# A change to a kernel

A Trainium2 kernel in Tile for eight cores. Each change is traced through the code before it is run; then its result is given, and at the end why.

## The inputs

From the reference program:

~~~python
kernel_name = 'mk_flamingo_gated_d1_seqx_r8_c1f298'
~~~

The reference program's inputs, by name, type and shape, before any split over the cores:

~~~text
x: bfloat16 [32, 64, 256]
ctx_2048: bfloat16 [32, 64, 256]
g_xattn: bfloat16 [1]
g_ffn: bfloat16 [1]
L0_xattn_Wq: bfloat16 [256, 256]
L0_xattn_bq: bfloat16 [256]
L0_xattn_Wkv: bfloat16 [256, 512]
L0_xattn_bkv: bfloat16 [512]
L0_xattn_Wp: bfloat16 [256, 256]
L0_xattn_bp: bfloat16 [256]
L0_ffn_router_weight: bfloat16 [8, 256]
L0_ffn_gate_up_proj: bfloat16 [8, 352, 256]
L0_ffn_down_proj: bfloat16 [8, 256, 176]
L0_ffn_sh_gate_w: bfloat16 [704, 256]
L0_ffn_sh_up_w: bfloat16 [704, 256]
L0_ffn_sh_down_w: bfloat16 [256, 704]
L0_ffn_shared_gate_w: bfloat16 [1, 256]
~~~

## The kernel

This version passes the check below.

~~~python
import numpy as np
import concourse.bass as bass
from concourse import mybir
from concourse.kernels.custom_comms.mesh import tile_mesh_allgather_device, tile_mesh_alltoall_device
AF = mybir.ActivationFunctionType
ALU = mybir.AluOpType
AX = mybir.AxisListType
ENG = mybir.EngineType
F32 = mybir.dt.float32
F16 = mybir.dt.float16
BF = mybir.dt.bfloat16
GROUPS = [list(range(8))]
CORE = ("core_a", "core_b", "hbm")
MAGIC = 12582912.0
NT = 16
LEAD = 7
def input_shard_spec():
    return {
        "L0_xattn_Wq": (None, CORE),
        "L0_xattn_bq": (CORE,),
    }
def kernel(tc, ins, outs):
    nc = tc.nc
    x = ins["x"][:, :, :].rearrange("b s d -> (b s) d")
    ctx = ins["ctx_2048"][:, :, :].rearrange("b s d -> (b s) d")
    out = outs[0][:, :, :].rearrange("b s d -> (b s) d")
    Wq, bq = ins["L0_xattn_Wq"], ins["L0_xattn_bq"]
    Wkv, bkv = ins["L0_xattn_Wkv"], ins["L0_xattn_bkv"]
    Wp, bp = ins["L0_xattn_Wp"], ins["L0_xattn_bp"]
    rw, gup, dwn = ins["L0_ffn_router_weight"], ins["L0_ffn_gate_up_proj"], ins["L0_ffn_down_proj"]
    sg, su, sd = ins["L0_ffn_sh_gate_w"], ins["L0_ffn_sh_up_w"], ins["L0_ffn_sh_down_w"]
    sgw = ins["L0_ffn_shared_gate_w"]
    pid = nc.partition_id()
    cst_np = np.zeros((128, 257), np.float32)
    cst_np[:, 0:128] = np.eye(128)
    for h in range(2):
        for d in range(16):
            cst_np[h * 16 + d, 128 + h * 32 + d] = 1.0
    cst_np[64:, 256] = 255.0
    cst_d = nc.inline_tensor(cst_np, name="cst_c")
    ind_np = np.zeros((9, 2176), np.float16)
    for f in range(2112):
        ind_np[min(f // 176, 8), f] = 1.0
    ind_d = nc.inline_tensor(ind_np, name="ind_c")
    dd = nc.dram_tensor("down_cols", [256, 2176], BF)
    with (
        tc.sbuf_pool(name="const", bufs=1) as cp,
        tc.sbuf_pool(name="work", bufs=2) as wp,
        tc.sbuf_pool(name="epool", bufs=11) as ep,
        tc.psum_pool(name="ps1", bufs=2) as ps1,
        tc.psum_pool(name="ps2", bufs=3) as ps2,
        tc.psum_pool(name="ps3", bufs=1) as ps3,
    ):
        ctxT = cp.tile([128, 2, 2048], BF, name="ctxT")
        xT = cp.tile([128, 2, 2048], BF, name="xT")
        sqT = cp.tile([128, 2, 2048], BF, name="sqT")
        wkv = cp.tile([128, 2, 64], BF, name="wkv")
        bkv_s = cp.tile([128, 64], BF, name="bkv_s")
        wq = cp.tile([128, 2, 32], BF, name="wq")
        cst = cp.tile([128, 257], F32, name="cst")
        bqb = cp.tile([128, 32], BF, name="bqb")
        gts = cp.tile([128, 2], BF, name="gts")
        bpb = cp.tile([128, 256], BF, name="bpb")
        wps = cp.tile([128, 2, 256], BF, name="wps")
        rws = cp.tile([9, 256], BF, name="rws")
        xown = cp.tile([128, 2, 256], BF, name="xown")
        wgT = cp.tile([128, 2, 2112], BF, name="wgT")
        wuT = cp.tile([128, 2, 2112], BF, name="wuT")
        dT = cp.tile([128, 17, 256], BF, name="dT")
        ind = cp.tile([9, 17, 128], F16, name="ind")
        ident = cst[:, 0:128]
        nc.vector.memset(bkv_s[:], 0.0)
        def tr(eng, dst, src, r0, r1):
            eng.dma_start_transpose(out=dst[:, :, r0:r1], in_=src[r0:r1, :])
        tbl = cp.tile([1, 1], F32, name="tbl")
        nc.vector.memset(tbl[:], 0.0)
        xh = cp.tile([128, 2, 256], BF, name="xh")
        tr(nc.sync, ctxT, ctx, 0, 512)
        with nc.allow_non_contiguous_dma(reason="column slices of the kv weights"):
            for p in range(2):
                nc.scalar.dma_start(
                    out=wkv[:, :, p * 32 : p * 32 + 32],
                    in_=Wkv[:, bass.ds(pid * 32 + p * 256, 32)].rearrange("(k p) n -> p k n", p=128),
                )
            nc.scalar.dma_start(
                out=bkv_s[0:1, :],
                in_=bkv[:].rearrange("(p n) -> p n", p=2)[:, bass.ds(pid * 32, 32)].unsqueeze(0),
            )
        nc.scalar.activation(tbl[:], tbl[:], AF.Sqrt)
        nc.gpsimd.dma_start(out=wq[:], in_=Wq[:, :].rearrange("(k p) n -> p k n", p=128))
        nc.gpsimd.dma_start(out=xh[:], in_=x[0:256, :].rearrange("(t p) d -> p t d", p=128))
        nc.gpsimd.dma_start(out=cst[:], in_=cst_d[:, :])
        nc.gpsimd.dma_start(out=bqb[:], in_=bq[:].partition_broadcast(128))
        tr(nc.sync, xT, x, 0, 256)
        tr(nc.sync, ctxT, ctx, 512, 1024)
        tr(nc.sync, ctxT, ctx, 1024, 1536)
        tr(nc.sync, ctxT, ctx, 1536, 2048)
        tr(nc.sync, xT, x, 256, 1024)
        tr(nc.sync, xT, x, 1024, 2048)
        nc.sync.dma_start(out=gts[:, 0:1], in_=ins["g_xattn"][:].partition_broadcast(128))
        nc.sync.dma_start(out=gts[:, 1:2], in_=ins["g_ffn"][:].partition_broadcast(128))
        nc.sync.dma_start(out=rws[0:8, :], in_=rw[:, :])
        nc.sync.dma_start(out=rws[8:9, :], in_=sgw[:, :])
        nc.sync.dma_start(out=ind[:], in_=ind_d[:, :].rearrange("e (c r) -> e c r", r=128))
        nc.sync.dma_start(out=bpb[:], in_=bp[:].partition_broadcast(128))
        nc.sync.dma_start(out=wps[:], in_=Wp[:, :].rearrange("(k p) n -> p k n", p=128))
        for g in range(2):
            nc.sync.dma_start(out=xown[:, g, :], in_=x[bass.ds(pid * 128 + g * 1024, 128), :])
        nc.sync.dma_start(
            out=dd[:, 0:1408].rearrange("h (e i) -> h e i", e=8), in_=dwn[:, :, :].rearrange("e h i -> h e i")
        )
        nc.sync.dma_start(out=dd[:, 1408:2112], in_=sd[:, :])
        nc.sync.dma_start(out=dd[:, 2112:2176], in_=sd[:, 0:64])
        for e in range(8):
            nc.sync.dma_start_transpose(out=wgT[:, :, e * 176 : (e + 1) * 176], in_=gup[e, 0:176, :])
            nc.sync.dma_start_transpose(out=wuT[:, :, e * 176 : (e + 1) * 176], in_=gup[e, 176:352, :])
        nc.sync.dma_start_transpose(out=wgT[:, :, 1408:2112], in_=sg[:, :])
        nc.sync.dma_start_transpose(out=wuT[:, :, 1408:2112], in_=su[:, :])
        nc.sync.dma_start_transpose(out=dT[:], in_=dd[:, :])
        zer = cp.tile([128, 512], BF, name="zer")
        nc.vector.memset(zer[:], 0.0)
        sel0 = cp.tile([128, 128], BF, name="sel0")
        nc.vector.memset(sel0[:], 0.0)
        nc.vector.memset(sel0[0:1, :], 1.0)
        ones32 = cp.tile([32, 128], F32, name="ones32")
        nc.vector.memset(ones32[:], 1.0)
        o256 = cp.tile([128, 128], BF, name="o256")
        nc.vector.memset(o256[:], 1.0 / 256.0)
        k1024 = cp.tile([128, 1], F16, name="k1024")
        nc.vector.memset(k1024[:], 1024.0)
        one16 = cp.tile([128, 1], BF, name="one16")
        nc.vector.memset(one16[:], 1.0 / 256.0)
        mhalf = cp.tile([128, NT], F32, name="mhalf")
        nc.vector.memset(mhalf[:], -0.5)
        Kn = cp.tile([128, NT, 2, 64], BF, name="Kn")
        Qn = cp.tile([128, NT, 2, 64], BF, name="Qn")
        nc.gpsimd.memset(Kn[:, :, :, 50:64], 0.0)
        nc.gpsimd.memset(Kn[:, :, :, 48:50], 1.0)
        nc.gpsimd.memset(Qn[:, :, :, 48:64], 0.0)
        Vst = cp.tile([128, NT, 128], F16, name="Vst")
        nc.gpsimd.memset(Vst[:, :, 64:128], 1.0)
        for h in range(2):
            nc.gpsimd.memset(Vst[:, :, h * 32 + 16 : h * 32 + 32], 0.0)
        identb = cp.tile([128, 128], BF, name="identb")
        bq4 = cp.tile([128, 32], F32, name="bq4")
        wc = cp.tile([128, 2, 32], F32, name="wc")
        wch = cp.tile([128, 2, 2, 33], BF, name="wch")
        cms = cp.tile([128, 32], F32, name="cms")
        nc.vector.memset(wch[:, 0, :, 32:33], 1.0 / 256.0)
        nc.vector.memset(wch[:, 1, :, 32:33], 0.0)
        KT = cp.tile([128, 2048], BF, name="KT")
        ks = cp.tile([128, NT, 64], F32, name="ks")
        rs = cp.tile([128, NT], F32, name="rs")
        qs = cp.tile([128, NT, 34], F32, name="qs")
        QT1 = cp.tile([128, 2048], BF, name="QT1")
        QT2 = cp.tile([128, 2048], BF, name="QT2")
        svc = cp.tile([128, 2], F32, name="svc")
        vof = cp.tile([128, 1], F32, name="vof")
        tg = cp.tile([128, 2], F32, name="tg")
        rwT = cp.tile([128, 2, 9], F32, name="rwT")
        osend = [cp.tile([128, 8, 18], F32, name=f"osend{g}") for g in range(2)]
        orecv = [cp.tile([128, 8, 18], F32, name=f"orecv{g}") for g in range(2)]
        def quant(src, dst, n, order, name, te):
            sh = [128, n, 2, 16]
            lo_at, hi2_at = (16, 32) if order == "k" else (32, 16)
            am, sc, ri = (cp.tile([128, n, 2], F32, name=f"{v}{name}") for v in ("am", "sc", "ri"))
            qi, qh = (cp.tile(sh, F32, name=f"{v}{name}") for v in ("qi", "qh"))
            nc.vector.tensor_reduce(am[:], src, AX.X, ALU.max, apply_absolute_value=True)
            yield
            nc.vector.tensor_scalar(sc[:], am[:], 1.0 / 127.0, 1e-8, ALU.mult, ALU.max)
            yield
            nc.vector.reciprocal(ri[:], sc[:])
            yield
            te.tensor_tensor(qi[:], src, ri[:].unsqueeze(3).to_broadcast(sh), ALU.mult)
            yield
            nc.vector.tensor_scalar(qi[:], qi[:], MAGIC, MAGIC + 127.0, ALU.add, ALU.min)
            yield
            nc.vector.tensor_scalar(qi[:], qi[:], MAGIC - 127.0, MAGIC, ALU.max, ALU.subtract)
            yield
            hi = dst[:, :, :, 0:16]
            scb = sc[:].unsqueeze(3).to_broadcast(sh)
            if te is nc.vector:
                nc.vector.tensor_tensor(hi, qi[:], scb, ALU.mult)
            te.tensor_tensor(qh[:], qi[:], scb, ALU.mult)
            yield
            if te is not nc.vector:
                nc.scalar.copy(hi, qh[:])
                yield
            te.tensor_tensor(dst[:, :, :, lo_at : lo_at + 16], qh[:], hi, ALU.subtract)
            nc.scalar.copy(dst[:, :, :, hi2_at : hi2_at + 16], hi)
            yield
        def run(*gens, steps=None):
            gens = list(gens)
            n = 0
            while gens and (steps is None or n < steps):
                for g in list(gens):
                    try:
                        next(g)
                    except StopIteration:
                        gens.remove(g)
                n += 1
        V = {}
        def k_proj(q):
            pool, tag = (ps1, "s1") if q < 2 else (ps2, "s2")
            kv = pool.tile([128, 4, 64], F32, tag=tag, name="kvp")
            for j in range(4):
                t = q * 4 + j
                for k in range(2):
                    nc.tensor.matmul(
                        kv[:, j, :], ctxT[:, k, t * 128 : (t + 1) * 128], wkv[:, k, :], start=(k == 0), stop=False
                    )
                nc.tensor.matmul(kv[:, j, :], sel0[:], bkv_s[:], start=False, stop=True)
            nc.scalar.copy(ks[:, q * 4 : q * 4 + 4, :], kv[:])
        def k_quant(q):
            src = ks[:, q * 4 : q * 4 + 4, 0:32].rearrange("p t (h d) -> p t h d", h=2)
            return quant(src, Kn[:, q * 4 : q * 4 + 4, :, :], 4, "k", f"k{q}", nc.vector)
        def k_trans(q):
            tp = ps2.tile([128, 512], BF, tag="s2", name="ktp")
            for j in range(4):
                nc.tensor.transpose(
                    tp[:, j * 128 : (j + 1) * 128], Kn[:, q * 4 + j, :, :].rearrange("p h c -> p (h c)"), identb[:]
                )
            nc.scalar.copy(KT[:, q * 512 : (q + 1) * 512], tp[:])
        def squares(t0, n):
            c = slice(t0 * 128, (t0 + n) * 128)
            if t0 == 2:
                nc.gpsimd.tensor_tensor(sqT[:, :, c], xT[:, :, c], xT[:, :, c], ALU.mult)
            else:
                nc.scalar.activation(sqT[:, :, c], xT[:, :, c], AF.Square)
        def q_proj(t0, n):
            qp = ps2.tile([128, n, 34], F32, tag="s2", name="qp")
            for j in range(n):
                c = slice((t0 + j) * 128, (t0 + j + 1) * 128)
                for k in range(2):
                    for s in range(2):
                        nc.tensor.matmul(
                            qp[:, j, 0:33],
                            xT[:, k, c],
                            wch[:, s, k, :],
                            start=(k == 0 and s == 0),
                            stop=(k == 1 and s == 1),
                        )
            for j in range(n):
                c = slice((t0 + j) * 128, (t0 + j + 1) * 128)
                for k in range(2):
                    nc.tensor.matmul(qp[:, j, 33:34], sqT[:, k, c], one16[:], start=(k == 0), stop=(k == 1))
            nc.scalar.copy(qs[:, t0 : t0 + n, :], qp[:])
        def q_norm(t0, n):
            te = nc.gpsimd
            sl = slice(t0, t0 + n)
            m2 = cp.tile([128, n], F32, name=f"m2{t0}")
            v = cp.tile([128, n], F32, name=f"v{t0}")
            mean = qs[:, sl, 32]
            te.tensor_tensor(m2[:], mean, mean, ALU.mult)
            te.tensor_tensor(v[:], qs[:, sl, 33], m2[:], ALU.subtract)
            te.tensor_scalar(v[:], v[:], 0.0, 1e-5, ALU.max, ALU.add)
            nc.scalar.activation(m2[:], v[:], AF.Sqrt)
            yield
            nc.vector.reciprocal(rs[:, sl], m2[:])
            q = cp.tile([128, n, 32], F32, name=f"qn{t0}")
            te.tensor_tensor(q[:], qs[:, sl, 0:32], rs[:, sl].unsqueeze(2).to_broadcast([128, n, 32]), ALU.mult)
            te.tensor_tensor(q[:], q[:], bq4[:].unsqueeze(1).to_broadcast([128, n, 32]), ALU.add)
            yield
            src = q[:].rearrange("p t (h d) -> p t h d", h=2)
            yield from quant(src, Qn[:, sl, :, :], n, "q", f"q{t0}", te)
        def q_stats():
            st = cp.tile([128, 2, 6], F32, name="qst")
            mv = cp.tile([128, 2, 2], F32, name="qmv")
            nc.vector.bn_stats(st[:, 0, :], xh[:, 0, :])
            yield
            nc.vector.bn_stats(st[:, 1, :], xh[:, 1, :])
            yield
            for j in range(2):
                nc.vector.bn_aggr(mv[:, j, :], st[:, j, :])
            yield
            ve = cp.tile([128, 2], F32, name="qve")
            nc.vector.tensor_scalar(ve[:], mv[:, :, 1], 1e-5, None, ALU.add)
            nc.gpsimd.tensor_tensor(rs[:, 0:2], ve[:], mhalf[:, 0:2], ALU.pow)
            yield
        def q_weights(cm):
            nc.vector.tensor_copy(cms[:], cm[:])
            yield
            nc.vector.tensor_tensor(wc[:], wq[:], cms[:].unsqueeze(1).to_broadcast([128, 2, 32]), ALU.subtract)
            yield
            nc.vector.tensor_scalar(wc[:], wc[:], 0.25, None, ALU.mult)
            yield
            nc.vector.tensor_copy(wch[:, 0, :, 0:32], wc[:])
            yield
            nc.vector.tensor_tensor(wch[:, 1, :, 0:32], wc[:], wch[:, 0, :, 0:32], ALU.subtract)
            yield
        def q_first():
            qp = ps2.tile([128, 2, 32], F32, tag="s2", name="qp0")
            for j in range(2):
                c = slice(j * 128, (j + 1) * 128)
                for k in range(2):
                    for w in range(2):
                        nc.tensor.matmul(
                            qp[:, j, :],
                            xT[:, k, c],
                            wch[:, w, k, 0:32],
                            start=(k == 0 and w == 0),
                            stop=(k == 1 and w == 1),
                        )
            q = cp.tile([128, 2, 32], F32, name="qn0")
            V["q0"] = (qp, q)
        def q_first_quant():
            qp, q = V["q0"]
            for j in range(2):
                nc.vector.scalar_tensor_tensor(q[:, j, :], qp[:, j, :], rs[:, j : j + 1], bq4[:], ALU.mult, ALU.add)
            yield
            src = q[:].rearrange("p t (h d) -> p t h d", h=2)
            yield from quant(src, Qn[:, 0:2, :, :], 2, "q", "q0", nc.vector)
        def q_trans(t0, n):
            tp = ps2.tile([128, n * 128], BF, tag="s2", name="qtp")
            for j in range(n):
                nc.tensor.transpose(
                    tp[:, j * 128 : (j + 1) * 128], Qn[:, t0 + j, :, :].rearrange("p h c -> p (h c)"), identb[:]
                )
            nc.scalar.copy(QT1[:, t0 * 128 : (t0 + n) * 128], tp[:])
        def v_scale(part):
            if part == 0:
                V["vam"] = vam = cp.tile([128, 32], F32, name="vam")
                nc.vector.tensor_reduce(
                    vam[:], ks[:, :, 32:64].rearrange("p t c -> p c t"), AX.X, ALU.max, apply_absolute_value=True
                )
                return
            vam = V["vam"]
            vp = ps3.tile([128, 512], F32, tag="acc", name="vp")
            nc.tensor.transpose(vp[0:32, 0:128], vam[:], ident)
            V["vp"] = vp
        def v_bcast(part):
            if part == 1:
                vp2 = ps3.tile([128, 512], F32, tag="acc", name="vp2")
                nc.tensor.matmul(vp2[:, 0:32], ones32[:], V["dg"][:], start=True, stop=True)
                nc.tensor.matmul(vp2[:, 32:33], cst[0:32, 128:256], V["sv"][:], start=True, stop=True)
                V["rvb"] = rvb = cp.tile([128, 33], F32, name="rvb")
                nc.scalar.copy(rvb[:], vp2[:, 0:33])
                return
            V["sv"] = sv = cp.tile([32, 1], F32, name="sv")
            nc.vector.tensor_reduce(sv[:], V["vp"][0:32, 0:128], AX.X, ALU.max)
            nc.vector.tensor_scalar(sv[:], sv[:], 1.0 / 127.0, 1e-8, ALU.mult, ALU.max)
            rv = cp.tile([32, 1], F32, name="rv")
            nc.vector.reciprocal(rv[:], sv[:])
            dg = cp.tile([32, 32], F32, name="dg")
            nc.vector.tensor_scalar(dg[:], cst[0:32, 0:32], rv[:], None, ALU.mult)
            V["dg"] = dg
        def v_scaled():
            rvb = V["rvb"]
            vq = cp.tile([128, NT, 32], F32, name="vq")
            nc.gpsimd.tensor_tensor(
                vq[:], ks[:, :, 32:64], rvb[:, 0:32].unsqueeze(1).to_broadcast([128, NT, 32]), ALU.mult
            )
            nc.gpsimd.tensor_tensor(svc[:, 0:1], rvb[:, 32:33], cst[:, 256:257], ALU.add)
            nc.gpsimd.tensor_scalar(svc[:, 1:2], rvb[:, 32:33], -1.0, 0.0, ALU.mult, ALU.add)
            V["vq"] = vq
        def v_round():
            vq = V["vq"]
            nc.vector.tensor_scalar(vq[:], vq[:], MAGIC, MAGIC + 127.0, ALU.add, ALU.min)
            for h in range(2):
                nc.vector.tensor_scalar(
                    Vst[:, :, h * 32 : h * 32 + 16],
                    vq[:, :, h * 16 : h * 16 + 16],
                    MAGIC - 127.0,
                    MAGIC,
                    ALU.max,
                    ALU.subtract,
                )
        def v_sum():
            vsp = ps3.tile([128, 512], F32, tag="acc", name="vsp")
            for t in range(NT):
                nc.tensor.matmul(vsp[:, 0:1], Vst[:, t, :], k1024[:], start=(t == 0), stop=(t == NT - 1))
            nc.scalar.activation(vof[:], vsp[:, 0:1], AF.Identity, scale=svc[:, 1:2])
        mp, nm, Et, Rt, acc, accs = {}, {}, {}, {}, {}, {}
        S1 = {}
        def scores(i):
            t, kc = i // 4, i % 4
            S1[i] = s = ps1.tile([128, 2, 512], F32, tag="s1", name="s1")
            for h in range(2):
                nc.tensor.matmul(
                    s[:, h, :],
                    QT1[64 * h : 64 * h + 64, t * 128 : (t + 1) * 128],
                    KT[64 * h : 64 * h + 64, kc * 512 : (kc + 1) * 512],
                    start=True,
                    stop=True,
                )
        def row_max(i):
            t, kc = i // 4, i % 4
            if kc == 0:
                mp[t] = wp.tile([128, 4, 2], F32, name="mp")
            nc.vector.tensor_reduce(mp[t][:, kc, :], S1[i][:], AX.X, ALU.max)
            if kc == 3:
                nm[t] = wp.tile([128, 2], F32, name="nm")
                nc.vector.tensor_reduce(nm[t][:], mp[t][:].rearrange("p k h -> p h k"), AX.X, ALU.max, negate=True)
        def neg_max(t):
            nc.gpsimd.tensor_copy(Qn[:, t, :, 48:49], nm[t][:].unsqueeze(2))
            nc.gpsimd.tensor_tensor(Qn[:, t, :, 49:50], nm[t][:].unsqueeze(2), Qn[:, t, :, 48:49], ALU.subtract)
        def q2_trans(t):
            pool, tag = (ps3, "acc") if t < 15 else (ps1, "s1")
            tp = pool.tile([128, 128], BF, tag=tag, name="q2p")
            nc.tensor.transpose(tp[:], Qn[:, t, :, :].rearrange("p h c -> p (h c)"), identb[:])
            nc.scalar.copy(QT2[:, t * 128 : (t + 1) * 128], tp[:])
        def scores_t(j):
            tj, kj = j // 4, j % 4
            Et[j] = ep.tile([128, 2, 4, 128], F16, name="E")
            s2 = [ps2.tile([128, 4, 128], F32, tag="s2", name="s2") for _ in range(2)]
            for a in range(4):
                kt = kj * 4 + a
                for h in range(2):
                    nc.tensor.matmul(
                        s2[h][:, a, :],
                        KT[64 * h : 64 * h + 64, kt * 128 : (kt + 1) * 128],
                        QT2[64 * h : 64 * h + 64, tj * 128 : (tj + 1) * 128],
                        start=True,
                        stop=True,
                    )
            for h in range(2):
                nc.scalar.activation(Et[j][:, h, :, :], s2[h][:], AF.Exp)
            Rt[j] = ep.tile([128, 2, 4, 128], F16, name="R")
            eng = nc.vector if j >= 57 else nc.gpsimd
            eng.tensor_scalar(
                Rt[j][:].rearrange("p h a q -> p (h a q)"),
                Et[j][:].rearrange("p h a q -> p (h a q)"),
                255.0,
                1024.0,
                ALU.mult,
                ALU.add,
            )
        def values(js):
            for j in js:
                tj, kj = j // 4, j % 4
                if kj == 0:
                    acc[tj] = ps3.tile([128, 128], F32, tag="acc", name="acc")
                for a in range(4):
                    kt = kj * 4 + a
                    for m in range(4):
                        src = (Rt if m < 2 else Et)[j][:, m % 2, a, :]
                        nc.tensor.matmul(
                            acc[tj][32 * m : 32 * m + 32, :],
                            Vst[:, kt, 32 * m : 32 * m + 32],
                            src,
                            start=(kt == 0),
                            stop=(kt == NT - 1),
                            skip_group_check=True,
                        )
        def drain(t):
            accs[t] = wp.tile([128, 128], F32, name="accs")
            if t < 12:
                nc.scalar.activation(accs[t][:], acc[t][:], AF.Identity, bias=vof[:], scale=svc[:, 0:1])
            else:
                nc.vector.tensor_scalar(accs[t][:], acc[t][:], svc[:, 0:1], vof[:], ALU.mult, ALU.add)
        def out_trans(t):
            pool, tag = (ps3, "acc") if t < 12 else (ps1, "s1")
            op = pool.tile([128, 128], F32, tag=tag, name="op")
            nc.tensor.transpose(op[:], accs[t][:], ident)
            accs[t] = op
        def out_send(t):
            op4 = accs[t][:].rearrange("p (g c) -> p g c", c=32)
            o = osend[t // 8]
            copy = nc.scalar.copy if t < 12 else nc.vector.tensor_copy
            copy(o[:, t % 8, 0:16].bitcast(BF).rearrange("p (h d) -> p h d", h=2), op4[:, 0:2, 0:16])
            copy(o[:, t % 8, 16:18], op4[:, 2:4, 0])
        def exchange(g):
            tile_mesh_alltoall_device(tc, orecv[g][:], osend[g][:], replica_groups=GROUPS)
        F = [{}, {}]
        def fps(g):
            return ps1 if g == 0 else ps2
        def ftag(g):
            return "s1" if g == 0 else "s2"
        def warm(n):
            w = ps1.tile([128, 512], F32, tag="s1", name="warm")
            for _ in range(n):
                nc.tensor.matmul(w[:], zer[:, 0:128], zer[:], start=True, stop=True)
        def f_bias(g):
            F[g]["xb"] = xb = cp.tile([128, 256], F32, name=f"xb{g}")
            nc.vector.scalar_tensor_tensor(xb[:], bpb[:], tg[:, 0:1], xown[:, g, :], ALU.mult, ALU.add)
        def f_onorm(g):
            rz = wp.tile([128, 8, 2], F32, name="rz")
            F[g]["on"] = on = wp.tile([128, 8, 32], BF, name="on")
            nc.vector.reciprocal(rz[:], orecv[g][:, :, 16:18])
            nc.vector.tensor_tensor(
                on[:].rearrange("p r (h d) -> p r h d", h=2),
                orecv[g][:, :, 0:16].bitcast(BF).rearrange("p r (h d) -> p r h d", h=2),
                rz[:].unsqueeze(3).to_broadcast([128, 8, 2, 16]),
                ALU.mult,
            )
        def f_proj(g):
            on = F[g]["on"]
            tp = ps2.tile([128, 2, 128], BF, tag="s2", name="otp")
            for k in range(2):
                nc.tensor.transpose(tp[:, k, :], on[:].rearrange("p r c -> p (r c)")[:, k * 128 : (k + 1) * 128], identb[:])
            oT = wp.tile([128, 2, 128], BF, name="oT")
            (nc.scalar.copy if g == 0 else nc.vector.tensor_copy)(oT[:], tp[:])
            F[g]["oT"] = oT
        def f_wp(g):
            oT = F[g]["oT"]
            y = ps2.tile([128, 256], F32, tag="s2", name="y")
            for k in range(2):
                nc.tensor.matmul(y[:], oT[:, k, :], wps[:, k, :], start=(k == 0), stop=(k == 1))
            if g == 0:
                ys = cp.tile([128, 256], F32, name="ys")
                nc.scalar.copy(ys[:], y[:])
                y = ys
            F[g]["y"] = y
        def f_resid(g):
            F[g]["x1"] = x1 = cp.tile([128, 256], F32, name=f"x1{g}")
            nc.vector.scalar_tensor_tensor(x1[:], F[g]["y"][:], tg[:, 0:1], F[g]["xb"][:], ALU.mult, ALU.add)
            st2 = wp.tile([128, 6], F32, name="st2")
            F[g]["mv2"] = mv2 = wp.tile([128, 2], F32, name="mv2")
            nc.vector.bn_stats(st2[:], x1[:])
            nc.vector.bn_aggr(mv2[:], st2[:])
            F[g]["rstd"] = rstd = wp.tile([128, 1], F32, name="rstd")
            ve = wp.tile([128, 1], F32, name="ve")
            nc.vector.tensor_scalar(ve[:], mv2[:, 1:2], 1e-5, None, ALU.add)
            nc.gpsimd.tensor_tensor(rstd[:], ve[:], mhalf[:, 0:1], ALU.pow)
        def f_norm(g):
            F[g]["xcb"] = xcb = wp.tile([128, 256], BF, name="xcb")
            F[g]["xc"] = xc = wp.tile([128, 256], F32, name="xc")
            for o in (xcb, xc):
                nc.vector.tensor_scalar(o[:], F[g]["x1"][:], F[g]["mv2"][:, 0:1], F[g]["rstd"][:], ALU.subtract, ALU.mult)
        def f_xt(g):
            xb = ps2.tile([128, 2, 128], BF, tag="s2", name="xbp")
            for k in range(2):
                nc.tensor.transpose(xb[:, k, :], F[g]["xcb"][:, k * 128 : (k + 1) * 128], identb[:])
            F[g]["xnT"] = xnT = cp.tile([128, 2, 128], BF, name=f"xnT{g}")
            nc.scalar.copy(xnT[:], xb[:])
        def f_xft(g):
            xp = ps2.tile([128, 2, 128], F32, tag="s2", name="xp")
            for k in range(2):
                nc.tensor.transpose(xp[:, k, :], F[g]["xc"][:, k * 128 : (k + 1) * 128], ident)
            F[g]["xf"] = xf = wp.tile([128, 2, 128], F32, name="xf")
            (nc.scalar.copy if g == 0 else nc.vector.tensor_copy)(xf[:], xp[:])
        def f_route(g):
            xf = F[g]["xf"]
            lg = fps(g).tile([128, 9], F32, tag=ftag(g), name="lg")
            for k in range(2):
                nc.tensor.matmul(lg[:], xf[:, k, :], rwT[:, k, :], start=(k == 0), stop=(k == 1))
            F[g]["ls"] = ls = wp.tile([128, 9], F32, name="ls")
            nc.vector.tensor_copy(ls[:], lg[:])
            F[g]["m8"] = m8 = wp.tile([128, 8], F32, name="m8")
            nc.vector.max(m8[:], ls[:, 0:8])
            td2 = wp.tile([128, 2], F32, name="td2")
            nc.vector.tensor_tensor(td2[:, 0:1], m8[:, 0:1], m8[:, 1:2], ALU.subtract)
            nc.vector.tensor_copy(td2[:, 1:2], ls[:, 8:9])
            F[g]["td2"] = td2
        def f_tanh(g):
            td2 = F[g]["td2"]
            F[g]["th"] = th = wp.tile([128, 2], F32, name="th")
            nc.scalar.activation(th[:], td2[:], AF.Tanh, scale=0.5)
        def f_combine(g):
            ls, m8, th = F[g]["ls"], F[g]["m8"], F[g]["th"]
            u2 = wp.tile([128, 1], F32, name="u2")
            nc.vector.tensor_scalar(u2[:], th[:, 0:1], -0.5, 0.5, ALU.mult, ALU.add)
            F[g]["cb"] = cb = cp.tile([128, 9], F32, name=f"cb{g}")
            c2 = wp.tile([128, 8], F32, name="c2")
            nc.vector.tensor_scalar(cb[:, 0:8], ls[:, 0:8], m8[:, 1:2], u2[:], ALU.is_ge, ALU.mult)
            nc.vector.tensor_scalar(c2[:], ls[:, 0:8], m8[:, 0:1], th[:, 0:1], ALU.is_ge, ALU.mult)
            nc.vector.tensor_tensor(cb[:, 0:8], cb[:, 0:8], c2[:], ALU.add)
            nc.vector.tensor_scalar(cb[:, 8:9], th[:, 1:2], 0.5, 0.5, ALU.mult, ALU.add)
        def chunks(b):
            return range(4 * b, min(4 * b + 4, 17))
        def rows(c):
            return 128 if c < 16 else 64
        def f_cbt(g):
            tp = fps(g).tile([9, 128], F32, tag=ftag(g), name="cbp")
            nc.tensor.transpose(tp[:], F[g]["cb"][:], ident)
            F[g]["cbT"] = cbT = cp.tile([9, 128], F16, name=f"cbT{g}")
            nc.vector.tensor_copy(cbT[:], tp[:])
            F[g]["cbS"] = cp.tile([128, 17, 128], F16, name="cbS")
        def f_cbs(g, b, copy):
            p = fps(g).tile([128, 4, 128], F32, tag=ftag(g), name="cbb")
            cs = chunks(b)
            pr = rows(cs[0])
            for i, c in enumerate(cs):
                nc.tensor.matmul(p[0:pr, i, :], ind[:, c, 0:pr], F[g]["cbT"][:], start=True, stop=True)
            copy(F[g]["cbS"][0:pr, cs[0] : cs[-1] + 1, :], p[0:pr, 0 : len(cs), :])
        def f_gates(g, b):
            if g == 0 and b == 2:
                G = [ps2.tile([128, 4, 128], F32, tag="s2", name="G2") for _ in range(2)]
            else:
                G2 = ps1.tile([128, 2, 4, 128], F32, tag="s1", name="G")
                G = [G2[:, u, :, :] for u in range(2)]
            F[g]["G", b] = G
            for i, c in enumerate(chunks(b)):
                pr = rows(c)
                for u, w in ((0, wgT), (1, wuT)):
                    for k in range(2):
                        nc.tensor.matmul(
                            G[u][0:pr, i, :],
                            w[:, k, c * 128 : c * 128 + pr],
                            F[g]["xnT"][:, k, :],
                            start=(k == 0),
                            stop=(k == 1),
                        )
        def f_act(g, b):
            G, cs = F[g]["G", b], chunks(b)
            n, pr = len(cs), rows(cs[0])
            sl = wp.tile([128, 4, 128], F32, name="sl")
            nc.scalar.activation(sl[0:pr, 0:n, :], G[0][0:pr, 0:n, :], AF.Silu)
            F[g]["h1", b] = h1 = cp.tile([128, 4, 128], BF, name=f"h1{b}")
            nc.vector.tensor_tensor(h1[0:pr, 0:n, :], sl[0:pr, 0:n, :], G[1][0:pr, 0:n, :], ALU.mult)
        def f_comb(g, b):
            cs = chunks(b)
            n, pr = len(cs), rows(cs[0])
            F[g]["hT", b] = hT = cp.tile([128, 4, 128], BF, name=f"hT{b}")
            nc.vector.tensor_tensor(
                hT[0:pr, 0:n, :], F[g]["h1", b][0:pr, 0:n, :], F[g]["cbS"][0:pr, cs[0] : cs[-1] + 1, :], ALU.mult
            )
        def f_down(g, b):
            if b == 0:
                F[g]["z"] = ps3.tile([128, 256], F32, tag="acc", name="z")
            for i, c in enumerate(chunks(b)):
                pr = rows(c)
                nc.tensor.matmul(
                    F[g]["z"][:], F[g]["hT", b][0:pr, i, :], dT[0:pr, c, :], start=(c == 0), stop=(c == 16)
                )
        def f_out(g):
            F[g]["fo"] = fo = cp.tile([128, 256], BF, name=f"fo{g}")
            nc.vector.scalar_tensor_tensor(fo[:], F[g]["z"][:], tg[:, 1:2], F[g]["x1"][:], ALU.mult, ALU.add)
        def f_store(g):
            fa = cp.tile([128, 8, 256], BF, name=f"fa{g}")
            tile_mesh_allgather_device(tc, fa[:], F[g]["fo"][:], "R p f -> S p R f", replica_groups=GROUPS)
            nc.sync.dma_start(
                out=out[g * 1024 : (g + 1) * 1024, :].rearrange("(r p) d -> p r d", p=128), in_=fa[:]
            )
        with tc.manual_schedule(engines={ENG.PE, ENG.Activation, ENG.DVE, ENG.Pool}):
            wz = ps2.tile([128, 512], F32, tag="s2", name="wz")
            for _ in range(8):
                nc.tensor.matmul(wz[:], zer[:, 0:128], zer[:], start=True, stop=True)
            cm = ps3.tile([128, 32], F32, tag="acc", name="cm")
            for k in range(2):
                nc.tensor.matmul(cm[:], o256[:], wq[:, k, :], start=(k == 0), stop=(k == 1))
            run(q_weights(cm), q_stats())
            nc.gpsimd.tensor_copy(identb[:], ident)
            nc.vector.tensor_scalar(bq4[:], bqb[:], 0.25, None, ALU.mult)
            kq = [k_quant(q) for q in range(4)]
            k_proj(0)
            q_first()
            k_proj(1)
            k_proj(2)
            qq0 = q_first_quant()
            run(kq[0], steps=2)
            run(kq[0], qq0)
            k_trans(0)
            q_trans(0, 2)
            k_proj(3)
            scores(0)
            squares(2, 6)
            run(kq[1], kq[2])
            k_trans(1)
            scores(1)
            k_trans(2)
            q_proj(2, 6)
            row_max(0)
            run(kq[3], steps=5)
            qq1 = q_norm(2, 6)
            run(qq1, steps=1)
            row_max(1)
            scores(2)
            run(kq[3])
            k_trans(3)
            squares(8, 8)
            run(qq1, steps=1)
            row_max(2)
            scores(3)
            run(qq1, steps=4)
            q_proj(8, 8)
            qq2 = q_norm(8, 8)
            run(qq2, steps=1)
            nc.scalar.activation(tg[:], gts[:], AF.Tanh)
            row_max(3)
            pv_at, drain_at, op_at = {}, {}, {}
            for t in range(NT):
                p = {13: 65, 14: 67, 15: 69}.get(t, 4 * t + 15)
                pv_at[p] = [4 * t, 4 * t + 1]
                pv_at[p + 1] = [4 * t + 2, 4 * t + 3]
                drain_at[p + 1] = t
                op_at[{12: 65, 13: 67, 14: 69, 15: 71}.get(t, p + 3)] = t
            pv_at[69], pv_at[70], pv_at[71] = [60], [61], [62, 63]
            drain_at[71] = drain_at.pop(70)
            q2_at = {4 * t + 5: t for t in range(NT)}
            for i in range(4, 72):
                if i < 64:
                    scores(i)
                if i >= 4 and i % 4 == 0 and (i - 4) // 4 < NT:
                    neg_max((i - 4) // 4)
                if i < 64:
                    row_max(i)
                if i == 4:
                    run(qq1, steps=3)
                    v_scale(0)
                    run(qq2, steps=1)
                if i == 5:
                    run(qq1)
                if i == 6:
                    v_scale(1)
                    v_bcast(0)
                if i == 7:
                    q_trans(2, 2)
                    v_bcast(1)
                    v_scaled()
                if i == 8:
                    run(qq2, steps=4)
                if i == 9:
                    v_round()
                if i == 10:
                    run(qq2, steps=3)
                if i == 11:
                    v_sum()
                if i == 12:
                    run(qq2)
                if i == 13:
                    q_trans(4, 4)
                if i in (22, 30, 38, 46):
                    q_trans(8 + (i - 22) // 4, 2)
                if i == 64:
                    rp = ps2.tile([128, 2, 16], BF, tag="s2", name="rp")
                    for k in range(2):
                        nc.tensor.transpose(rp[:, k, 0:9], rws[:, k * 128 : (k + 1) * 128], identb[0:9, 0:9])
                    nc.vector.tensor_copy(rwT[:], rp[:, :, 0:9])
                if 0 <= i - LEAD < 64:
                    scores_t(i - LEAD)
                if i in pv_at:
                    values(pv_at[i])
                if i in drain_at:
                    drain(drain_at[i])
                if i in q2_at:
                    q2_trans(q2_at[i])
                if i in op_at:
                    out_trans(op_at[i])
                    out_send(op_at[i])
                    if op_at[i] % 8 == 7:
                        exchange(op_at[i] // 8)
                if i == 53:
                    f_onorm(0)
                if i == 55:
                    f_proj(0)
                    f_bias(0)
                if i == 56:
                    f_wp(0)
                if i == 57:
                    f_resid(0)
                if i == 60:
                    f_norm(0)
                if i == 62:
                    f_xt(0)
                    f_xft(0)
                if i == 64:
                    f_bias(1)
                    f_route(0)
                if i == 66:
                    f_tanh(0)
                    f_combine(0)
                if i == 68:
                    f_cbt(0)
                if i in (69, 70):
                    for b in range(0, 3) if i == 69 else range(3, 5):
                        f_cbs(0, b, nc.vector.tensor_copy)
                if i == 70:
                    f_gates(0, 0)
            f_gates(0, 1)
            f_gates(0, 2)
            f_act(0, 0)
            f_comb(0, 0)
            f_gates(0, 3)
            f_act(0, 1)
            f_comb(0, 1)
            f_gates(0, 4)
            f_act(0, 2)
            f_comb(0, 2)
            f_down(0, 0)
            f_down(0, 1)
            f_act(0, 3)
            f_comb(0, 3)
            f_onorm(1)
            f_proj(1)
            f_act(0, 4)
            f_comb(0, 4)
            f_down(0, 2)
            f_wp(1)
            f_down(0, 3)
            f_resid(1)
            f_down(0, 4)
            f_out(0)
            f_store(0)
            f_norm(1)
            warm(3)
            f_xt(1)
            f_xft(1)
            f_gates(1, 0)
            f_route(1)
            f_gates(1, 1)
            f_act(1, 0)
            f_tanh(1)
            f_combine(1)
            f_act(1, 1)
            f_cbt(1)
            f_gates(1, 2)
            f_act(1, 2)
            f_cbs(1, 0, nc.scalar.copy)
            f_cbs(1, 1, nc.scalar.copy)
            f_comb(1, 0)
            f_gates(1, 3)
            f_comb(1, 1)
            f_act(1, 3)
            f_cbs(1, 2, nc.scalar.copy)
            f_down(1, 0)
            f_comb(1, 2)
            f_gates(1, 4)
            f_act(1, 4)
            f_cbs(1, 3, nc.scalar.copy)
            f_cbs(1, 4, nc.scalar.copy)
            f_down(1, 1)
            f_comb(1, 3)
            f_down(1, 2)
            f_comb(1, 4)
            f_down(1, 3)
            f_down(1, 4)
            f_out(1)
            f_store(1)
~~~

## The check

Each version is built for the chip and then run in the instruction-level simulator with its race detector on. The run must end, and the outputs must be finite and agree with the reference within bounds. A version can fail by a data race, a semaphore race, a deadlock, NaN or inf, wrong values, a read of memory that it has not written, or a refusal by the build. The simulator fills memory that was never written with NaN and refuses most reads of bytes that still belong to an earlier tile. Tile gives a tile its slot at its first write; tiles of one tag take their slots in the order in which the code first writes them, while other ready work may be reordered; a deadlock over slots is found when the kernel is built.

## Change 1, to the kernel above

~~~diff
--- before.py
+++ after.py
@@ -395,14 +395,17 @@
             nc.gpsimd.tensor_copy(Qn[:, t, :, 48:49], nm[t][:].unsqueeze(2))
             nc.gpsimd.tensor_tensor(Qn[:, t, :, 49:50], nm[t][:].unsqueeze(2), Qn[:, t, :, 48:49], ALU.subtract)
         def q2_trans(t):
-            pool, tag = (ps3, "acc") if t < 15 else (ps1, "s1")
-            tp = pool.tile([128, 128], BF, tag=tag, name="q2p")
+            tp = ps3.tile([128, 128], BF, tag="acc", name="q2p")
             nc.tensor.transpose(tp[:], Qn[:, t, :, :].rearrange("p h c -> p (h c)"), identb[:])
             nc.scalar.copy(QT2[:, t * 128 : (t + 1) * 128], tp[:])
         def scores_t(j):
             tj, kj = j // 4, j % 4
             Et[j] = ep.tile([128, 2, 4, 128], F16, name="E")
-            s2 = [ps2.tile([128, 4, 128], F32, tag="s2", name="s2") for _ in range(2)]
+            if j >= 58 and j % 2 == 0:
+                s1 = ps1.tile([128, 2, 4, 128], F32, tag="s1", name="s1t")
+                s2 = [s1[:, h, :, :] for h in range(2)]
+            else:
+                s2 = [ps2.tile([128, 4, 128], F32, tag="s2", name="s2") for _ in range(2)]
             for a in range(4):
                 kt = kj * 4 + a
                 for h in range(2):
@@ -414,7 +417,7 @@
                         stop=True,
                     )
             for h in range(2):
-                nc.scalar.activation(Et[j][:, h, :, :], s2[h][:], AF.Exp)
+                nc.scalar.activation(Et[j][:, h, :, :], s2[h] if j >= 58 and j % 2 == 0 else s2[h][:], AF.Exp)
             Rt[j] = ep.tile([128, 2, 4, 128], F16, name="R")
             eng = nc.vector if j >= 57 else nc.gpsimd
             eng.tensor_scalar(
@@ -449,7 +452,7 @@
             else:
                 nc.vector.tensor_scalar(accs[t][:], acc[t][:], svc[:, 0:1], vof[:], ALU.mult, ALU.add)
         def out_trans(t):
-            pool, tag = (ps3, "acc") if t < 12 else (ps1, "s1")
+            pool, tag = (ps3, "acc") if t < 12 else (ps2, "s2")
             op = pool.tile([128, 128], F32, tag=tag, name="op")
             nc.tensor.transpose(op[:], accs[t][:], ident)
             accs[t] = op
@@ -573,14 +576,18 @@
             for i, c in enumerate(cs):
                 nc.tensor.matmul(p[0:pr, i, :], ind[:, c, 0:pr], F[g]["cbT"][:], start=True, stop=True)
             copy(F[g]["cbS"][0:pr, cs[0] : cs[-1] + 1, :], p[0:pr, 0 : len(cs), :])
-        def f_gates(g, b):
+        def f_gates(g, b, n=4):
             if g == 0 and b == 2:
                 G = [ps2.tile([128, 4, 128], F32, tag="s2", name="G2") for _ in range(2)]
             else:
                 G2 = ps1.tile([128, 2, 4, 128], F32, tag="s1", name="G")
                 G = [G2[:, u, :, :] for u in range(2)]
             F[g]["G", b] = G
-            for i, c in enumerate(chunks(b)):
+            f_gates2(g, b, chunks(b)[:n])
+        def f_gates2(g, b, cs):
+            G = F[g]["G", b]
+            for c in cs:
+                i = c - 4 * b
                 pr = rows(c)
                 for u, w in ((0, wgT), (1, wuT)):
                     for k in range(2):
@@ -670,15 +677,13 @@
             row_max(3)
             pv_at, drain_at, op_at = {}, {}, {}
             for t in range(NT):
-                p = {13: 65, 14: 67, 15: 69}.get(t, 4 * t + 15)
+                p = {13: 66, 14: 68, 15: 70}.get(t, 4 * t + 15)
                 pv_at[p] = [4 * t, 4 * t + 1]
                 pv_at[p + 1] = [4 * t + 2, 4 * t + 3]
                 drain_at[p + 1] = t
-                op_at[{12: 65, 13: 67, 14: 69, 15: 71}.get(t, p + 3)] = t
-            pv_at[69], pv_at[70], pv_at[71] = [60], [61], [62, 63]
-            drain_at[71] = drain_at.pop(70)
+                op_at[{12: 66, 13: 68, 14: 70, 15: 72}.get(t, p + 3)] = t
             q2_at = {4 * t + 5: t for t in range(NT)}
-            for i in range(4, 72):
+            for i in range(4, 70):
                 if i < 64:
                     scores(i)
                 if i >= 4 and i % 4 == 0 and (i - 4) // 4 < NT:
@@ -712,11 +717,11 @@
                     q_trans(4, 4)
                 if i in (22, 30, 38, 46):
                     q_trans(8 + (i - 22) // 4, 2)
-                if i == 64:
+                if i == 14:
                     rp = ps2.tile([128, 2, 16], BF, tag="s2", name="rp")
                     for k in range(2):
                         nc.tensor.transpose(rp[:, k, 0:9], rws[:, k * 128 : (k + 1) * 128], identb[0:9, 0:9])
-                    nc.vector.tensor_copy(rwT[:], rp[:, :, 0:9])
+                    nc.scalar.copy(rwT[:], rp[:, :, 0:9])
                 if 0 <= i - LEAD < 64:
                     scores_t(i - LEAD)
                 if i in pv_at:
@@ -752,28 +757,39 @@
                     f_combine(0)
                 if i == 68:
                     f_cbt(0)
-                if i in (69, 70):
-                    for b in range(0, 3) if i == 69 else range(3, 5):
-                        f_cbs(0, b, nc.vector.tensor_copy)
-                if i == 70:
-                    f_gates(0, 0)
+            scores_t(63)
+            out_trans(14)
+            out_send(14)
+            values([60])
+            values([61])
+            f_gates(0, 0)
+            values([62, 63])
+            drain(15)
+            f_cbs(0, 0, nc.scalar.copy)
+            out_trans(15)
+            out_send(15)
+            exchange(1)
+            f_act(0, 0)
             f_gates(0, 1)
             f_gates(0, 2)
-            f_act(0, 0)
+            f_cbs(0, 1, nc.vector.tensor_copy)
             f_comb(0, 0)
+            f_act(0, 1)
             f_gates(0, 3)
-            f_act(0, 1)
+            f_cbs(0, 2, nc.vector.tensor_copy)
             f_comb(0, 1)
+            f_act(0, 2)
             f_gates(0, 4)
-            f_act(0, 2)
+            f_cbs(0, 3, nc.scalar.copy)
             f_comb(0, 2)
             f_down(0, 0)
             f_down(0, 1)
             f_act(0, 3)
+            f_cbs(0, 4, nc.scalar.copy)
             f_comb(0, 3)
             f_onorm(1)
+            f_act(0, 4)
             f_proj(1)
-            f_act(0, 4)
             f_comb(0, 4)
             f_down(0, 2)
             f_wp(1)
@@ -786,30 +802,31 @@
             warm(3)
             f_xt(1)
             f_xft(1)
-            f_gates(1, 0)
+            f_gates(1, 0, 2)
             f_route(1)
-            f_gates(1, 1)
+            f_gates2(1, 0, [2, 3])
             f_act(1, 0)
             f_tanh(1)
+            f_gates(1, 1)
+            f_act(1, 1)
             f_combine(1)
-            f_act(1, 1)
+            f_gates(1, 2)
             f_cbt(1)
-            f_gates(1, 2)
             f_act(1, 2)
+            f_gates(1, 3)
             f_cbs(1, 0, nc.scalar.copy)
-            f_cbs(1, 1, nc.scalar.copy)
+            f_cbs(1, 1, nc.vector.tensor_copy)
             f_comb(1, 0)
-            f_gates(1, 3)
+            f_act(1, 3)
+            f_gates(1, 4)
+            f_cbs(1, 2, nc.scalar.copy)
             f_comb(1, 1)
-            f_act(1, 3)
-            f_cbs(1, 2, nc.scalar.copy)
             f_down(1, 0)
-            f_comb(1, 2)
-            f_gates(1, 4)
             f_act(1, 4)
             f_cbs(1, 3, nc.scalar.copy)
+            f_comb(1, 2)
+            f_down(1, 1)
             f_cbs(1, 4, nc.scalar.copy)
-            f_down(1, 1)
             f_comb(1, 3)
             f_down(1, 2)
             f_comb(1, 4)
~~~

### Trace

1. The diff in order.
 - `q2_trans`: t = 15 moves from `ps1`/"s1" to `ps3`/"acc".
 - `scores_t`: even j >= 58 (58, 60, 62) use one "s1" tile `[128, 2, 4, 128]` F32 in place of two "s2" tiles. The Exp source becomes an AP there.
 - `out_trans`: t >= 12 moves from "s1" to "s2".
 - `f_gates` gains `n=4`; its loop becomes `f_gates2`, with `i = c - 4 * b`.
 - Schedule tables: p becomes 66, 68, 70 for t = 13, 14, 15, and ops move to 66, 68, 70, 72. The loop ends at i = 69.
 - `rp` moves from i = 64 to i = 14, and its copy goes to ScalarE.
 - Tail of g = 0: `scores_t(63)`, `out_trans(14)`, values 60..63, `drain(15)` and `exchange(1)` are written out, and the `f_cbs(0, b)` calls are spread between gates and acts.
 - Tail of g = 1: gates, acts and `f_cbs` are interleaved anew.

2. PSUM budget. "s1" has 2 slots of 4 KiB (4 banks), "s2" has 3 banks and "acc" has 1, so 8 banks in total. The new `s1t` tile is 2·4·128·4 = 4096 bytes, the existing slot size. Each matmul writes 128 columns inside one half, so one bank. Space closes.

3. Is every tile of values and drains still covered? t = 12: values at 63 and 64, drain 64, op 66. t = 13: values 66 and 67, drain 67, op 68. t = 14: values 68 and 69, drain 69, op 70, which lies past the loop, but `out_trans(14)` and `out_send(14)` stand after it. t = 15: `values([60])`, `values([61])`, `values([62, 63])`, `drain(15)`, `out_trans(15)`, `exchange(1)`. In the loop `scores_t` reaches j = 62, and 63 is written out. Nothing is lost or doubled.

4. Are E and R written before use, and do 11 slots suffice? `values` of 56 and 57 at i = 68 follow `scores_t(61)`; 58 and 59 at i = 69 follow `scores_t(62)`. For slots, `scores_t(59)` at i = 66 needs values of 48, done at i = 63. `scores_t(61)` at 68 needs 50, done at 64. `scores_t(62)` needs 51, done at 64. `scores_t(63)` needs 52, done at 66. Closed.

5. Single "acc" slot. `q2_trans(15)` falls at i = 65. `acc[12]` is drained at 64 and `acc[13]` is first written at 66. The q2 tile is copied out by `nc.scalar.copy(QT2...)` within 65. `neg_max(15)` at 64 precedes it, and `scores_t(60)` at 67 reads QT2 after it. Closed.

6. `rp` at i = 14: `identb` was written before the loop and `rws` is filled by two DMAs ordered by dependency. The transposes have 9 columns, so an odd count zeroes the half-word after column 8, per the Trainium skill's PSUM page. Only `rp[:, :, 0:9]` is read, each k starts at 32 bytes, and the ScalarE read goes to SBUF. Legal.

7. "s2" near the end: `scores_t(63)` takes two slots and releases them by Exp. `op` 14 is released by `out_send(14)`. `op` 15 likewise, before `f_gates(0, 2)` takes two slots. `f_act(0, 2)` releases those. Closed.

8. "s1" inside the loop: S1[63] is freed by `row_max(63)`. Then come `lg` at 64 (freed by the copy to `ls`), s1t 58 at 65, s1t 60 at 67, `cbp` at 68 and s1t 62 at 69, each freed before the second one after it. Closed.

9. "s1" in the tail of g = 0. `fps(0)` is `ps1`, so every `f_cbs(0, b)` takes an "s1" slot; `f_gates(0, b)` takes one too except for b = 2. A G tile is held until `f_act` has run Silu on ScalarE and the multiply on VectorE. By hand:
 - `f_gates(0, 0)`: G0 live. `f_cbs(0, 0)`: second slot, freed by its copy. `f_act(0, 0)` frees G0.
 - `f_gates(0, 1)`: G1 live. `f_gates(0, 2)` uses "s2". `f_cbs(0, 1)`: second slot, freed by the VectorE copy. `f_act(0, 1)` frees G1.
 - `f_gates(0, 3)`: G3 live. `f_cbs(0, 2)`: second slot, freed. `f_act(0, 2)` frees only the "s2" pair.
 - `f_gates(0, 4)`: G4 takes the slot of `f_cbs(0, 2)`. G3 and G4 are both live.
 - `f_cbs(0, 3, nc.scalar.copy)`: needs a third "s1" slot. `bufs=2` has none.

10. Could G3 be freed before that? Its only readers are in `f_act(0, 3)`, which is written after `f_cbs(0, 3, nc.scalar.copy)`, `f_comb(0, 2)` and two `f_down` calls. G4's readers are later still, in `f_act(0, 4)`. All four compute engines are named in `tc.manual_schedule(engines={ENG.PE, ENG.Activation, ENG.DVE, ENG.Pool})`, so each of them keeps the written order. The cycle is then: the `ind` matmul of `f_cbs(0, 3)` waits for G3's slot; that release waits for the Silu of `f_act(0, 3)`; that Silu stands behind the copy of `f_cbs(0, 3)` on ScalarE; and the copy waits for the matmul. If slots rotate strictly, G4 itself asks for G3's slot. Its matmuls on PE then precede those of `f_cbs(0, 3)`, which the ScalarE copy ahead of Silu needs, so the cycle is the same.

11. Did the earlier order hold such a triple? There all `f_cbs(0, b)` ran at i = 69 and 70, before `f_gates(0, 1)`, and each was freed by its VectorE copy. Later only G tiles used "s1": G3 and G4 together, two slots. The new interleaving makes the third holder.

12. Tail of g = 1. `f_cbs(1, b)` and `lg` use "s2", so "s1" carries only G tiles, and each `f_act(1, b)` precedes `f_gates(1, b + 1)`. `f_gates(1, 0, 2)` covers chunks 0 and 1, and `f_gates2(1, 0, [2, 3])` covers the rest before `f_act(1, 0)`. Each `f_comb(1, b)` follows its `f_cbs` and `f_act`. No fault there.

13. Weighing: steps 2 to 8 and 12 close. Steps 9 and 10 leave one slot cycle, independent of timing, since two live G tiles fill "s1" and the third tile's consumer sits ahead of the releasing Silu on ScalarE. It should be reported as a deadlock over slots when the kernel is built, before any value is computed.

Verdict before the run: it deadlocks (chance of passing: 4 in 100).

### Result

The version deadlocked.

~~~text
concourse.bass_interp.DeadlockException: Deadlock detected!
Tile cbb_3309 (needed by I-3310, InstMatmult from kernel.py::577) is waiting for a slot of tag 's1' of pool 'ps1' (bufs=2); all of that tag's slots are held by G_3275, G_3304.
If the tiles on a line above must be live at the same time, raise bufs= for their tag or give some of them another tag.
Core 0, ins I-3311, InstMatmult from kernel.py::577 deadlocked waiting for instruction I-3310, InstMatmult from kernel.py::577 to start in instruction I-3311
Core 0, ins I-3312, InstMatmult from kernel.py::577 deadlocked waiting for instruction I-3311, InstMatmult from kernel.py::577 to start in instruction I-3312
Core 0, ins I-3314, InstTensorCopy from kernel.py::578 deadlocked waiting for instruction I-3311, InstMatmult from kernel.py::577 to complete in instruction I-3314
Core 0, ins I-3314, InstTensorCopy from kernel.py::578 deadlocked waiting for instruction I-3313, InstMatmult from kernel.py::577 to complete in instruction I-3314
Core 0, ins I-3314, InstTensorCopy from kernel.py::578 deadlocked waiting for instruction I-3312, InstMatmult 
~~~

## Trying a fix

Steps 9 and 10 found this: `cbb_3309` is the `f_cbs(0, 3, nc.scalar.copy)` tile, and `G_3275` and `G_3304` are G3 and G4, filling 's1' (`bufs=2`). Its copy must release the slot before G4 is written. The message's end is cut.

~~~diff
--- before.py
+++ after.py
@@ -780,6 +780,6 @@
             f_comb(0, 1)
             f_act(0, 2)
+            f_cbs(0, 3, nc.scalar.copy)
             f_gates(0, 4)
-            f_cbs(0, 3, nc.scalar.copy)
             f_comb(0, 2)
             f_down(0, 0)
~~~

With G3 live, the tiles of `f_cbs(0, 2)`, `f_cbs(0, 3)` and then G4 use the other slot in turn, each freed by a copy already reachable. `f_cbs(0, 4)` stands after `f_act(0, 3)`, which frees G3. No PSUM is added, and group 1 keeps its `f_cbs` tiles in "s2". The main risk is a later race or slot cycle hidden by the first stop; the recount finds none. Chance of passing: 88 in 100.

The patched version passed the check.

The run confirms that the swap clears the deadlock, though it was not run on a chip. It cures the fault, keeping the interleaving but giving up G4's chance to start before the ScalarE copy of `f_cbs(0, 3)`. "must release the slot before G4 is written" is too strong: placing the call after `f_act(0, 3)` also serves by count. "each freed by a copy" is false of G4, which the multiply of `f_act(0, 4)` frees.

## Why change 1 failed

The deciding rule is that the tiles of one tag share its `bufs` slots, and it is in the message. The order of the releases comes from the code, where `tc.manual_schedule` keeps each listed engine to the written order. The passing kernel ran every `f_cbs(0, b)` at i = 69 and 70, before two G tiles were live.

On a chip. The build stops while the instructions are being ordered, so no program exists and nothing reaches a chip.

The trace in hindsight. Steps 9 and 10 decided it, with the right pair of holders and the right waiting tile.

Step 11 is false: "Later only G tiles used "s1"". In the earlier kernel `out_trans(15)` at i = 71 and `warm(3)` also took "s1" slots after the `f_cbs` calls. Its count of two for G3 and G4 stands.

Step 12 is false in "so "s1" carries only G tiles": `warm(3)` takes one before `f_gates(1, 0, 2)`. It has no waiting reader, so nothing blocks.

Step 10's branch "If slots rotate strictly" was a guess. The message shows G4 holding a slot beside G3, so it took the free one. The patched version passed, so the check found no second fault behind the first.

To carry over. When a manually ordered tail is interleaved anew, list the live tiles of each PSUM tag at every new first write, including helpers that choose their pool by argument. Check that the reader freeing a slot does not itself wait for the waiting tile's first write, whether through its data or through the written order of any engine. Here it stood behind the waiting tile's own reader on ScalarE.
